# Graph network layer: edge messages, segment sums, and a gated recurrent update

A Trainium2 kernel in raw Bass, and a series of changes to it. Each change is traced through the code, then its result is given.

The kernel first normalises the node features in 14 batches, with the work split over VectorE, GpSimd and ScalarE. TensorE transposes each batch and multiplies it by part of `w1`, and SP stores the products in `p_rows`. It then walks 125 chunks of five edge groups: GpSimd gathers product rows, VectorE builds one-hot matrices from node indices, and TensorE forms pre-activations and segment sums that are added into `acc`. A gated recurrent update and a residual add follow two to three chunks behind and write `out`, and a flag can select a general path instead of the windowed one. Every hand-over between engines and DMAs is a counted semaphore, with one semaphore per group, set or batch parity where buffers rotate.

## The inputs

The reference program's inputs, by name, type and shape:

~~~text
x: float32 [12500, 128]
src: int32 [400000]
dst: int32 [400000]
edge_attr_32: float32 [400000, 32]
L0_gnn_w1: float32 [288, 128]
L0_gnn_b1: float32 [128]
L0_gnn_w2: float32 [128, 128]
L0_gnn_b2: float32 [128]
L0_gnn_w_ih: float32 [128, 384]
L0_gnn_b_ih: float32 [384]
L0_gnn_w_hh: float32 [128, 384]
L0_gnn_b_hh: float32 [384]
~~~

## The kernel

This version passes the check below. Parts that the changes do not touch are left out, as marked.

~~~python
from contextlib import ExitStack
import concourse.bass as bass
from concourse import mybir
ALU = mybir.AluOpType
ACT = mybir.ActivationFunctionType
AX = mybir.AxisListType
F32 = mybir.dt.float32
I32 = mybir.dt.int32
P = 128
EPS = 1e-05
N = 12500
NT = -(-N // P)
NPAD = NT * P
NB = 7
LOADS_AHEAD = 4
N_ZERO_DVE = N // 3
POOL_FROM = 2
ACT_FROM = 6
BATCHES = NT // NB
TAIL = N - (NT - 1) * P
assert BATCHES % 2 == 0 and BATCHES * NB == NT
E = 400000
T = 5
G = 5
GE = T * P
GROUPS = E // GE
CHUNKS = GROUPS // G
TILES = GROUPS * T
assert CHUNKS * G * GE == E
ED = 32
WB = P - ED
W = WB - 1
BMAX = N - W
FN = N // CHUNKS
assert FN * CHUNKS == N
LAG = 2
LN = LAG * FN
SETS = ((0, 1, 2), (3, 4))
NSETS = len(SETS)
SET_OF = {s: k for k, members in enumerate(SETS) for s in members}
STARTS = {members[0]: k for k, members in enumerate(SETS)}
ENDS = {members[-1]: k for k, members in enumerate(SETS)}
ONEHOT_PLACE = (0, 1, 2, 0, 1)
AHEAD = 3
PGAP = P + 4
PICKED = 3
PICKS_ACT = (32, 32, 32, 32, 0)
N_ACT = sum(PICKS_ACT)
assert N_ACT == P
IN_RANGE = "src holds node indices, 0 to N - 1"
BASE_IN_RANGE = "the window's base is a least node index, and a minimum holds it at BMAX"
D = 128
GATES = 3 * D
ROW = D + 4
def gather_tiles(s):
    return T - 1 if s == PICKED else T
def gnn_kernel(nc, x, src_cols, dst_cols, dst_rows, src_tiles, dst_tiles, ea_t, w1, b1, w2, b2, w_ih, b_ih, w_hh, b_hh, out):
    p_rows = nc.dram_tensor("p_rows", [NPAD, D], F32, kind="Internal").ap()
    base_f_dram = nc.dram_tensor("base_f_dram", [CHUNKS, NSETS], F32, kind="Internal").ap()
    base_i_dram = nc.dram_tensor("base_i_dram", [CHUNKS, NSETS], I32, kind="Internal").ap()
    q_rows = nc.dram_tensor("q_rows", [NPAD, D], F32, kind="Internal").ap()
    sum_rows = nc.dram_tensor("sum_rows", [NPAD, ROW], F32, kind="Internal").ap()
    with ExitStack() as ctx:
        def sb(name, shape, dt=F32):
            return ctx.enter_context(nc.sbuf_tensor(name, shape, dt))
        def sem(name):
            return ctx.enter_context(nc.semaphore(name))
        def sems(name, n):
            return [sem(f"{name}{i}") for i in range(n)]
# ... lines 70 to 74 left out
        SW = NB * D
# ... lines 76 to 85 left out
        wih_sb = low[:, at:at + GATES]
        at += GATES
        xn = [low[:, at + k * NB * D:at + (k + 1) * NB * D] for k in range(2)]
        at += 2 * NB * D
        hT_batch = [low[:, at + k * NB * D:at + (k + 1) * NB * D] for k in range(2)]
        at += 2 * NB * D
        base_i = low[ED:ED + 1, at:at + CHUNKS * NSETS].bitcast(I32)
        at += CHUNKS * NSETS
        assert at <= NPAD
        HALF = P // 2
        pick_act = [low[k * ED:k * ED + 1, 0:CHUNKS * HALF].bitcast(I32) for k in (2, 3)]
        dst_int = sb("dst_int", [P, G * T], I32)
        dst_rel = sb("dst_rel", [P, G * T])
        rows = sb("rows", [P, G, T, D])
        onehot = sb("onehot", [P, 1 + max(ONEHOT_PLACE), T, WB])
        base_bc = sb("base_bc", [P, CHUNKS * NSETS])
        lhs = sb("lhs", [P, G, T, PGAP])
        dst_row = sb("dst_row", [WB, G, GE], I32)
        node_at = sb("node_at", [P, CHUNKS * NSETS])
        iota_p = sb("iota_p", [P, 1])
# ... lines 106 to 157 left out
        ps = ctx.enter_context(nc.psum_tensor("ps", [P, 4096], F32))
# ... lines 159 to 185 left out
            "dst_rel_ready", "ones_set", "acc_zeroed", "deg_zeroed", "iota_kept"))
        idx_in, ea_in, dst_row_in, rows_in = (sems(n, G) for n in ("idx_in", "ea_in", "dst_row_in", "rows_in"))
        onehot_ready, lhs_ready, pre_ready = (sems(n, G) for n in ("onehot_ready", "lhs_ready", "pre_ready"))
        summed, message_ready, seg_ready = (sems(n, G) for n in ("summed", "message_ready", "seg_ready"))
        h_win_ready, q_ready, rhs_ready, acc_added, counted = (sems(n, NSETS) for n in (
            "h_win_ready", "q_ready", "rhs_ready", "acc_added", "counted"))
        gates_ready, rz_ready, n_pre_ready, cand_ready, upd_ready, back_ready, out_ready, x_fin_in, stored = (sem(n) for n in (
            "gates_ready", "rz_ready", "n_pre_ready", "cand_ready", "upd_ready", "back_ready", "out_ready", "x_fin_in", "stored"))
        fin_chain = sem("fin_chain")
        pick_in, picked_act = (sem(n) for n in ("pick_in", "picked_act"))
        g_zeroed, g_mask_set, g_scattered, g_chain, g_b1_in = (sem(n) for n in ("g_zeroed", "g_mask_set", "g_scattered", "g_chain", "g_b1_in"))
        g_h_ready, g_q_ready, g_q_copied, g_q_stored = (sem(n) for n in ("g_h_ready", "g_q_ready", "g_q_copied", "g_q_stored"))
        g_src_in, g_dst_in = (sem(n) for n in ("g_src_in", "g_dst_in"))
        g_gathered = sems("g_gathered", 3)
        g_bc_ready, g_bcT_ready, g_new_ready = (sem(n) for n in ("g_bc_ready", "g_bcT_ready", "g_new_ready"))
        g_ea_in, g_pre_ready, g_summed, g_message_ready, g_seg_ready = (v[0] for v in (ea_in, pre_ready, summed, message_ready, seg_ready))
        g_sums_in, g_sumsT_ready, g_sumsT_kept = (sem(n) for n in ("g_sums_in", "g_sumsT_ready", "g_sumsT_kept"))
        block = ctx.enter_context(nc.Block())
        def wait(eng, s, value):
            if not (isinstance(value, int) and value <= 0):
                eng.wait_ge(s, value)
        def before(c, s, back):
            c2, s2 = (c, s - back) if s >= back else (c - 1, s - back + G)
            return None if isinstance(c, int) and c2 < 0 else (c2, s2)
        def after(c, s, ahead):
            return (c, s + ahead) if s + ahead < G else (c + 1, s + ahead - G)
        def exists(group):
            return group is not None and not (isinstance(group[0], int) and group[0] >= CHUNKS)
        def onehot_holder(c, s):
            return before(c, s, next(b for b in range(1, G + 1) if ONEHOT_PLACE[(s - b) % G] == ONEHOT_PLACE[s]))
        def set_before(c, k):
            c2, k2 = (c, k - 1) if k else (c - 1, NSETS - 1)
            return None if isinstance(c, int) and c2 < 0 else (c2, k2)
        def over_chunks(eng, body, first=0):
            for c in range(first, LAG + 2):
                body(c)
            with eng.Fori(LAG + 2, CHUNKS - 1) as c:
                body(c)
            body(CHUNKS - 1)
        def finishing(c):
            known = isinstance(c, int)
            return (c - LAG if not known or LAG <= c < CHUNKS else None, c - LAG - 1 if not known or c > LAG else None)
# ... lines 228 to 239 left out
        def _(sp):
            def load_x(k, par):
                xv = x[0:(NT - 1) * P, :].rearrange("(n p) f -> p n f", p=P)
                sp.dma_start(xt[:, bass.ds(k * NB, NB), :], xv[:, bass.ds(k * NB, NB), :]).then_inc(x_in[par], 16)
            pv = p_rows.rearrange("(n p) f -> p n f", p=P)
            def store(i, par):
                sp.wait_ge(p_copied[par], i + 1)
                sp.dma_start(pv[:, bass.ds((i * 2 + par) * NB, NB), :], stage[par]).then_inc(p_stored[par], 16)
            def load_next(i, par):
                sp.wait_ge(x_in[par], i * 16)
                load_x(i * 2 + par, par)
            load_x(0, 0)
            load_x(1, 1)
            sp.dma_start(w1_src, w1[0:D, :]).then_inc(w1_in, 16)
            for i in range(1, LOADS_AHEAD):
                for par in range(2):
                    load_next(i, par)
            sp.wait_ge(pad_zeroed, 1)
            sp.dma_start(xt[0:TAIL, NT - 1, :], x[(NT - 1) * P:N, :]).then_inc(x_tail_in, 16)
            sp.dma_start(rhs[WB:P, :, :], w1[2 * D:2 * D + ED, :].unsqueeze(1).to_broadcast([ED, NSETS, D])).then_inc(weights_in, 16)
            sp.dma_start(rhs[W:WB, :, :], b1.unsqueeze(0).unsqueeze(0).to_broadcast([1, NSETS, D])).then_inc(weights_in, 16)
            sp.dma_start(w1_dst[:], w1[D:2 * D, :]).then_inc(weights_in, 16)
            sp.dma_start(w2_sb, w2).then_inc(weights_in, 16)
            sp.dma_start(wih_sb, w_ih).then_inc(weights_in, 16)
            sp.dma_start(whh_sb[:], w_hh).then_inc(weights_in, 16)
            sp.dma_start(dst_nat, dst_rows).then_inc(dstn_in, 16)
            sp.dma_start(w1_keep[:], w1[0:D, :]).then_inc(weights_in, 16)
            turns = BATCHES // 2 - LOADS_AHEAD
            with sp.Fori(0, turns - 1) as i:
                for par in range(2):
                    load_next(i + LOADS_AHEAD, par)
                    store(i, par)
            i = turns - 1
            load_next(i + LOADS_AHEAD, 0)
            store(i, 0)
            k = BATCHES - 1
            sp.wait_ge(x_in[1], k // 2 * 16)
            xv = x[0:(NT - 1) * P, :].rearrange("(n p) f -> p n f", p=P)
            sp.dma_start(xt[:, k * NB:NT - 1, :], xv[:, k * NB:NT - 1, :]).then_inc(x_in[1], 16)
            store(i, 1)
            def load_indices(c, s):
                wait(sp, rows_in[s], c * (16 * gather_tiles(s)))
                sp.dma_start(idx[:, s, :], src_cols[bass.ds(c * (G * P) + s * P, P), :]).then_inc(idx_in[s], 16)
            for s in range(G):
                load_indices(0, s)
            with sp.Fori(turns, BATCHES // 2) as i:
                for par in range(2):
                    store(i, par)
            def load_destinations(c):
                wait(sp, dst_rel_ready, c)
                sp.dma_start(dst_int[:], dst_cols[:, bass.ds(c * (G * T), G * T)]).then_inc(dst_in, 16)
            def load_group(c, s):
                wait(sp, lhs_ready[s], c)
                sp.dma_start(dst_row[:, s, :], dst_rows[bass.ds(c, 1), s * GE:(s + 1) * GE].to_broadcast([WB, GE])).then_inc(dst_row_in[s], 16)
                wait(sp, pre_ready[s], c)
                sp.dma_start(lhs[WB:P, s, :, 0:P],
                             ea_t[:, bass.ds(c * (G * GE) + s * GE, GE)].rearrange("f (t p) -> f t p", t=T)).then_inc(ea_in[s], 16)
            def chunk(c):
                for s in range(G):
# ... lines 299 to 305 left out
            def fast():
# ... lines 307 to 309 left out
                sp.wait_ge(acc_zeroed, 2)
                for par in range(2):
                    sp.wait_ge(p_stored[par], BATCHES // 2 * 16)
                    sp.wait_ge(hT_kept[par], BATCHES // 2)
                sp.dma_start(deg[0:1, 0:N], acc[0:1, 0:N]).then_inc(deg_zeroed, 16)
                sp.wait_ge(ranges_ready, 1)
                sp.wait_ge(w2ih_copied, 2)
                tile = PICKED * T + T - 1
                nodes = src_tiles.rearrange("(c k) p -> k c p", k=G * T)[tile:tile + 1, :, :]
                for k, row in enumerate(pick_act):
                    sp.dma_start(row.rearrange("o (c e) -> o c e", e=HALF), nodes[:, :, k * HALF:(k + 1) * HALF]).then_inc(pick_in, 16)
                over_chunks(sp, chunk)
            def general():
                for s in range(G):
                    sp.wait_ge(rows_in[s], 16 * gather_tiles(s))
                sp.dma_start(g_b1, b1.unsqueeze(0)).then_inc(g_b1_in, 16)
                with sp.Fori(0, NT) as j:
                    sp.wait_ge(g_q_copied, j + 1)
                    sp.dma_start(q_rows[bass.ds(j * P, P), :], g_q).then_inc(g_q_stored, 16)
                with sp.Fori(0, TILES) as t:
                    sp.wait_ge(g_scattered, t * 16 + 16)
                    sp.dma_start(g_src, src_tiles[bass.ds(t, 1), :].rearrange("o p -> p o")).then_inc(g_src_in, 16)
                    sp.dma_start(g_dst, dst_tiles[bass.ds(t, 1), :].rearrange("o p -> p o")).then_inc(g_dst_in, 16)
                    sp.dma_start(lhs[WB:P, 0, 0, 0:P], ea_t[:, bass.ds(t * P, P)]).then_inc(g_ea_in, 16)
                sp.wait_ge(g_scattered, TILES * 16 + 16)
                def load_sums(j):
                    wait(sp, g_sumsT_ready, j)
                    sp.dma_start(g_sum, sum_rows[bass.ds(j * P, P), :]).then_inc(g_sums_in, 16)
                load_sums(0)
                with sp.Fori(1, NT) as j:
                    load_sums(j)
            choose(sp, fast, general)
        @block.gpsimd
        def _(pool):
# ... lines 344 to 350 left out
            nc.gpsimd.affine_select(out=ident[:], in_=ident[:], compare_op=ALU.not_equal, fill=1.0, base=0,
                                    pattern=[[-1, P]], channel_multiplier=1).then_inc(consts_ready, 1)
            def normalise(i, par, first):
                pool.wait_ge(shift_ready[par], i + 1)
                if not first:
                    pool.wait_ge(xT_ready[par], i)
                k = ACT_FROM - POOL_FROM
                xr = acc[:, bass.ds((i * 2 + par) * (NB * D) + POOL_FROM * D, k * D)].rearrange("p (n f) -> p n f", f=D)
                y = xn[par][:, POOL_FROM * D:ACT_FROM * D].rearrange("p (n f) -> p n f", f=D)
                scale, offset = (v[:, par, POOL_FROM:ACT_FROM].unsqueeze(2).to_broadcast([P, k, D]) for v in (rstd, shift))
                nc.gpsimd.tensor_tensor(y, xr, scale, ALU.mult).then_inc(scaled[par], 1)
                pool.wait_ge(scaled[par], i + 1)
                nc.gpsimd.tensor_tensor(y, y, offset, ALU.add).then_inc(xn_pool_ready[par], 1)
# ... lines 364 to 368 left out
            for par in range(2):
                pool.wait_ge(p_stored[par], BATCHES // 2 * 16)
            arrived_reg = pool.alloc_register("indices_arrived")
            def chunk(c):
# ... lines 373 to 376 left out
                for s in range(G):
                    pool.wait_ge(p_stored[1], BATCHES // 2 * 16)
                    pool.wait_ge(idx_in[s], arrived)
                    wait(pool, seg_ready[s], c)
                    for t in range(gather_tiles(s)):
                        pool.indirect_dma_start(
# ... lines 383 to 385 left out
            def general():
                for s in range(G):
                    pool.wait_ge(rows_in[s], 16 * gather_tiles(s))
                nc.gpsimd.memset(g_zero, 0.0).then_inc(g_zeroed, 1)
                nc.gpsimd.memset(g_one, 1.0).then_inc(g_zeroed, 1)
                nc.gpsimd.memset(g_earlier, 1.0).then_inc(g_zeroed, 1)
                pool.wait_ge(g_zeroed, 3)
                nc.gpsimd.affine_select(out=g_earlier, in_=g_earlier, compare_op=ALU.is_gt, fill=0.0, base=0,
                                        pattern=[[-1, P]], channel_multiplier=1).then_inc(g_mask_set, 1)
                pool.wait_ge(g_q_stored, NT * 16)
                pool.dma_start(sum_rows.rearrange("(n p) f -> p n f", p=P),
                               g_zero.unsqueeze(1).to_broadcast([P, NT, ROW])).then_inc(g_scattered, 16)
                arrived = pool.alloc_register("tile_arrived")
                with pool.Fori(0, TILES) as t:
                    pool.reg_add(arrived, t * 16, 16)
                    pool.wait_ge(p_stored[1], BATCHES // 2 * 16)
                    pool.wait_ge(g_src_in, arrived)
                    pool.wait_ge(g_dst_in, arrived)
                    pool.wait_ge(g_scattered, arrived)
                    for gathered, (buffer, table, index) in zip(g_gathered, ((g_p, p_rows, g_src), (g_q, q_rows, g_dst), (g_sum, sum_rows, g_dst))):
                        pool.indirect_dma_start(out=buffer, out_offset=None, in_=table[:, :],
                                                in_offset=bass.IndirectOffsetOnAxis(ap=index, axis=0)).then_inc(gathered, 16)
                    pool.reg_add(arrived, t, 1)
                    pool.wait_ge(flag_ready, 1)
                    pool.wait_ge(g_new_ready, arrived)
                    pool.indirect_dma_start(out=sum_rows[:, :], out_offset=bass.IndirectOffsetOnAxis(ap=g_out_idx, axis=0),
                                            in_=g_new, in_offset=None, bounds_check=NPAD - 1,
                                            oob_is_err=False).then_inc(g_scattered, 16)
            choose(pool, lambda: over_chunks(pool, chunk, 1), general)
        @block.scalar
        def _(act):
            act.dma_start(b2_col[:], b2.unsqueeze(1)).then_inc(bias_in, 16)
            act.dma_start(bih_col[:], b_ih).then_inc(bias_in, 16)
            act.dma_start(bhh_col[:], b_hh).then_inc(bias_in, 16)
            act.wait_ge(eps_set, 1)
            nc.scalar.activation(table_load[:], eps_col[:], ACT.Sqrt)
            def deviation(i, par):
                act.wait_ge(aggr_done[par], i + 1)
                nc.scalar.activation(std[:, par, :], mv[:, par, :, 1], ACT.Sqrt, bias=eps_col[:]).then_inc(std_ready[par], 1)
            def normalise(i, par, first):
                act.wait_ge(shift_ready[par], i + 1)
                if not first:
                    act.wait_ge(xT_ready[par], i)
                for t in range(ACT_FROM, NB):
                    last = nc.scalar.activation(xn[par][:, t * D:(t + 1) * D],
                                                acc[:, bass.ds((i * 2 + par) * (NB * D) + t * D, D)], ACT.Identity,
                                                bias=shift[:, par, t:t + 1], scale=rstd[:, par, t:t + 1])
                last.then_inc(xn_act_ready[par], 1)
            def relu_tiles(i, par, first):
                act.wait_ge(xT_ready[par], i + 1)
                if not first:
                    act.wait_ge(p_ready[par], i)
                nc.scalar.activation(hT_batch[par], xT_ps[par], ACT.Relu).then_inc(hT_ready[par], 1)
                nc.scalar.activation(hT[:, bass.ds((i * 2 + par) * (NB * D), NB * D)], xT_ps[par], ACT.Relu).then_inc(hT_kept[par], 1)
            def copy_products(i, par, first):
                act.wait_ge(p_ready[par], i + 1)
                if not first:
                    act.wait_ge(p_stored[par], i * 16)
                nc.scalar.copy(stage[par].rearrange("p n f -> p (n f)"), p_ps[par]).then_inc(p_copied[par], 1)
            def turn(i, first):
                deviation(i, 1)
                normalise(i, 0, False)
# ... lines 448 to 483 left out
            act.dma_start(base_i, base_i_dram.rearrange("(o c) g -> o (c g)", o=1)).then_inc(base_i_in, 16)
            act.dma_start(base_bc[:], base_f_dram.rearrange("(o c) g -> o (c g)", o=1).to_broadcast([P, CHUNKS * NSETS])).then_inc(base_bc_in, 16)
            act.wait_ge(consts_ready, 1)
            nc.scalar.copy(acc[:, N_ZERO_DVE:N], zero_col[:].to_broadcast([P, N - N_ZERO_DVE])).then_inc(acc_zeroed, 1)
            act.wait_ge(base_i_in, 16)
            for par in range(2):
                act.wait_ge(hT_kept[par], BATCHES // 2)
            def copy_window(c, k):
                b = nc.values_load(base_i[0:1, bass.ds(c * NSETS + k, 1)], (mybir.EngineType.Activation,), min_val=0, max_val=BMAX,
                                   skip_runtime_bounds_check_because=BASE_IN_RANGE)
                old = set_before(c, k)
                if old:
                    act.wait_ge(q_ready[old[1]], old[0] + 1)
                nc.scalar.copy(h_win[:], hT[:, bass.ds(b, W)]).then_inc(h_win_ready[k], 1)
            def copy_q(c, k):
                act.wait_ge(q_ready[k], c + 1)
                wait(act, pre_ready[SETS[k][-1]], c)
                nc.scalar.copy(rhs[0:W, k, :], q_ps).then_inc(rhs_ready[k], 1)
            def load_picks(c, s):
                if isinstance(c, int) and c == 0:
                    act.wait_ge(pick_in, 32)
                _, nodes = nc.values_load_multi_w_load_instructions(
                    pick_act[s // 2][0:1, bass.ds(c * HALF + sum(PICKS_ACT[:s]) % HALF, PICKS_ACT[s])], (mybir.EngineType.Activation,),
                    min_val=0, max_val=N - 1, skip_runtime_bounds_check_because=IN_RANGE)
                return nodes
            def pick_columns(c, s, nodes):
                wait(act, pre_ready[PICKED], c)
                for e, node in enumerate(nodes, sum(PICKS_ACT[:s])):
                    last = nc.scalar.copy(picked[:, e:e + 1], hT[:, bass.ds(node, 1)])
                last.then_inc(picked_act, 1)
            def relu_message(c, s):
                act.wait_ge(summed[s], c + 1)
                m = rows[:, s, 0:gather_tiles(s), :]
                nc.scalar.activation(m, m, ACT.Relu).then_inc(message_ready[s], 1)
                if s == PICKED:
                    nc.scalar.activation(rows[:, s, T - 1, :], pre_ps[s % 2][:, (T - 1) * D:GE], ACT.Relu).then_inc(message_ready[s], 1)
            def load_x_fin(n):
                wait(act, out_ready, n)
                act.dma_start(x_fin[:], x[bass.ds(n * FN, FN), :]).then_inc(x_fin_in, 16)
            def gate_activations(n):
                act.wait_ge(gates_ready, n + 1)
                wait(act, upd_ready, n)
                for g in range(2):
                    last = nc.scalar.activation(rz[:, g, :], gate_ps[:, g, :], ACT.Sigmoid, bias=brz_col[:, g:g + 1])
                last.then_inc(rz_ready, 1)
            def candidate(n):
                act.wait_ge(n_pre_ready, n + 1)
                nc.scalar.activation(cand[:], cand[:], ACT.Tanh, bias=bih_col[:, 2:3]).then_inc(cand_ready, 1)
            def store(n):
                act.wait_ge(out_ready, n + 1)
                act.dma_start(out[bass.ds(n * FN, FN), :], out_fin[:]).then_inc(stored, 16)
# ... lines 535 to 554 left out
            def chunk(c):
                for s in range(G):
                    step(c, s)
# ... lines 558 to 585 left out
            def general():
                for s in range(G):
                    act.wait_ge(rows_in[s], 16 * gather_tiles(s))
                def q_tile(j):
                    wait(act, g_q_ready, j)
                    nc.scalar.copy(g_bc, hT[:, bass.ds(j * P, P)]).then_inc(g_h_ready, 1)
                    wait(act, g_q_stored, j * 16)
                    act.wait_ge(g_q_ready, j + 1)
                    nc.scalar.copy(g_q, seg_ps[:, 0:D]).then_inc(g_q_copied, 1)
                q_tile(0)
                with act.Fori(1, NT) as j:
                    q_tile(j)
                with act.Fori(0, TILES) as t:
                    act.wait_ge(g_summed, t + 1)
                    nc.scalar.activation(g_p, g_p, ACT.Relu).then_inc(g_message_ready, 1)
                with act.Fori(0, NT) as j:
                    act.wait_ge(g_sumsT_ready, j + 1)
                    nc.scalar.copy(acc[:, bass.ds(j * P, P)], seg_ps[:, 0:P])
                    nc.scalar.copy(deg[0:1, bass.ds(j * P, P)], gate_ps1[0:1, 0:P]).then_inc(g_sumsT_kept, 1)
                over_fin(act, fin)
                act.wait_ge(stored, CHUNKS * 16)
            choose(act, fast, general)
        @block.vector
        def _(dve):
# ... lines 610 to 615 left out
            turn_reg = dve.alloc_register("turn")
            def statistics(i, par, first):
                turn = 1
                if not first:
# ... lines 620 to 629 left out
                last.then_inc(aggr_done[par], 1)
            def scales(i, par, first):
                if not first:
                    dve.wait_ge(xn_pool_ready[par], i)
                dve.wait_ge(std_ready[par], i + 1)
                nc.vector.reciprocal(rstd[:, par, :], std[:, par, :]).then_inc(rstd_done[par], 1)
                dve.wait_ge(rstd_done[par], i + 1)
                nc.vector.scalar_tensor_tensor(out=shift[:, par, :], in0=mv[:, par, :, 0], scalar=-1.0, in1=rstd[:, par, :],
                                               op0=ALU.mult, op1=ALU.mult).then_inc(shift_ready[par], 1)
            def normalise(i, par, first):
                if not first:
                    dve.wait_ge(xT_ready[par], i)
                for t in range(POOL_FROM):
                    last = nc.vector.tensor_scalar(xn[par][:, t * D:(t + 1) * D],
                                                   acc[:, bass.ds((i * 2 + par) * (NB * D) + t * D, D)],
                                                   mv[:, par, t, 0:1], rstd[:, par, t:t + 1], ALU.subtract, ALU.mult)
                last.then_inc(xn_dve_ready[par], 1)
# ... lines 647 to 658 left out
                statistics(i + 1, 0, False)
                normalise(i, 1, False)
                scales(i + 1, 0, False)
            i = BATCHES // 2 - 1
            dve.wait_ge(x_tail_in, 16)
            statistics(i, 1, False)
            normalise(i, 0, False)
            scales(i, 1, False)
            normalise(i, 1, False)
            dve.wait_ge(dstn_in, 16)
            for k, members in enumerate(SETS):
                dn = dst_nat[:, members[0] * GE:(members[-1] + 1) * GE]
                nc.vector.tensor_reduce(gmin[0:CHUNKS, k:k + 1], dn, AX.X, ALU.min)
                last = nc.vector.tensor_reduce(gmax[0:CHUNKS, k:k + 1], dn, AX.X, ALU.max)
            link(last)
            link(nc.vector.tensor_scalar(base_f[0:CHUNKS, :], gmin[0:CHUNKS, :], float(BMAX), None, ALU.min))
            nc.vector.tensor_copy(base_n[0:CHUNKS, :], base_f[0:CHUNKS, :]).then_inc(ranges_ready, 1)
            link(nc.vector.tensor_tensor(gmax[0:CHUNKS, :], gmax[0:CHUNKS, :], base_f[0:CHUNKS, :], ALU.subtract))
            nc.vector.tensor_reduce(viol[0:CHUNKS, 0:1], gmax[0:CHUNKS, :], AX.X, ALU.max)
# ... lines 678 to 682 left out
            for par in range(2):
                dve.wait_ge(xT_ready[par], BATCHES // 2)
            nc.vector.memset(acc[:, 0:N_ZERO_DVE], 0.0).then_inc(acc_zeroed, 1)
            dve.wait_ge(bias_in, 48)
# ... lines 687 to 689 left out
            nc.vector.tensor_scalar(node_at[:], base_bc[:], iota_p[:], None, ALU.add).then_inc(ones_set, 1)
            nc.vector.memset(lhs[2 * ED:WB, :, :, 0:P], 1.0).then_inc(ones_set, 1)
            dve.wait_ge(hT_kept[0], BATCHES // 2)
            nc.vector.tensor_copy(iota_ps, iota_w[:]).then_inc(iota_kept, 1)
            dve.wait_ge(ones_set, 2)
            dve.wait_ge(iota_kept, 1)
            def relative(c):
                dve.wait_ge(dst_in, c * 16 + 16)
                wait(dve, onehot_ready[G - 1], c)
                for k, members in enumerate(SETS):
                    tiles = slice(members[0] * T, (members[-1] + 1) * T)
                    last = nc.vector.tensor_scalar(dst_rel[:, tiles], dst_int[:, tiles], base_bc[:, bass.ds(c * NSETS + k, 1)], None,
                                                   ALU.subtract)
                last.then_inc(dst_rel_ready, 1)
            def build_onehot(c, s):
                user = onehot_holder(c, s)
                if user:
                    dve.wait_ge(seg_ready[user[1]], user[0] + 1)
                dve.wait_ge(dst_rel_ready, c + 1)
                nc.vector.tensor_tensor(onehot[:, ONEHOT_PLACE[s], :, 0:W],
                                        dst_rel[:, s * T:(s + 1) * T].unsqueeze(2).to_broadcast([P, T, W]),
                                        iota_ps.unsqueeze(1).to_broadcast([P, T, W]), ALU.is_equal).then_inc(onehot_ready[s], 1)
            def build_lhs(c, s):
                dve.wait_ge(dst_row_in[s], c * 16 + 16)
                wait(dve, pre_ready[s], c)
                wait(dve, counted[SET_OF[s]], c)
                nc.vector.tensor_scalar(lhs[0:W, s, :, 0:P], dst_row[0:W, s, :].rearrange("w (t p) -> w t p", t=T),
                                        node_at[0:W, bass.ds(c * NSETS + SET_OF[s], 1)], 0.0, ALU.is_equal, ALU.add,
                                        accum_out=count[0:W, s:s + 1]).then_inc(lhs_ready[s], 1)
            def sum_counts(c, k):
                members = SETS[k]
                for s in members:
                    dve.wait_ge(lhs_ready[s], c + 1)
                wait(dve, seg_ready[members[-1]], c)
                nc.vector.tensor_reduce(set_count[0:W, k:k + 1], count[0:W, members[0]:members[-1] + 1], AX.X, ALU.add).then_inc(counted[k], 1)
            def add_pre(c, s):
                k = gather_tiles(s)
                dve.wait_ge(pre_ready[s], c + 1)
                dve.wait_ge(rows_in[s], c * (16 * k) + 16 * k)
                r = rows[:, s, 0:k, :].rearrange("p t f -> p (t f)")
                nc.vector.tensor_tensor(r, r, pre_ps[s % 2][:, 0:k * D], ALU.add).then_inc(summed[s], 1)
            def add_segments(c, k):
                b = nc.values_load(base_i[0:1, bass.ds(c * NSETS + k, 1)], (mybir.EngineType.DVE,), min_val=0, max_val=BMAX,
                                   skip_runtime_bounds_check_because=BASE_IN_RANGE)
                dve.wait_ge(seg_ready[SETS[k][-1]], c + 1)
# ... lines 735 to 755 left out
            def residual(n):
                dve.wait_ge(back_ready, n + 1)
                dve.wait_ge(x_fin_in, n * 16 + 16)
                wait(dve, stored, n * 16)
                nc.vector.tensor_tensor(out_fin[:], x_fin[:], back_ps, ALU.add).then_inc(out_ready, 1)
            def step(c, s):
# ... lines 762 to 769 left out
                    add_pre(*old)
                if exists((c, s)):
                    build_lhs(c, s)
                    if s in ENDS:
                        sum_counts(c, ENDS[s])
                if s != 1 and old:
                    add_pre(*old)
                if old:
                    build_onehot(*old)
                if s == 1 and exists((c, s)):
                    relative(c)
                if s == 1 and ending is not None:
                    candidate_pre(ending)
                if s == 2 and ending is not None:
                    update(ending)
                if s == 3 and ending is not None:
                    residual(ending)
            def chunk(c):
                for s in range(G):
                    step(c, s)
# ... lines 790 to 793 left out
            def finish_last():
# ... lines 795 to 800 left out
                dve.wait_ge(cand_ready, n + 1)
                nc.vector.tensor_tensor(last_upd, hT[:, N - LN:N], last_cand, ALU.subtract).then_inc(fin_chain, 1)
                dve.wait_ge(rz_ready, n + 2)
                dve.wait_ge(fin_chain, n * 3 + 2)
# ... lines 805 to 824 left out
            def general():
                dve.wait_ge(g_mask_set, 1)
                dve.wait_ge(g_q_stored, NT * 16)
                nc.vector.memset(g_new, 0.0)
                with dve.Fori(0, TILES) as t:
                    step = [0]
                    steps = 8
                    def then(ins):
                        step[0] += 1
                        ins.then_inc(g_chain, 1)
                        dve.wait_ge(g_chain, t * steps + step[0])
                    dve.wait_ge(g_dst_in, t * 16 + 16)
                    then(nc.vector.tensor_copy(g_dstf, g_dst))
                    nc.vector.tensor_copy(g_bc, g_dstf.to_broadcast([P, P])).then_inc(g_bc_ready, 1)
                    dve.wait_ge(g_bcT_ready, t + 1)
                    then(nc.vector.tensor_scalar(g_eq, g_dst_ps, g_dstf, None, ALU.is_equal))
                    then(nc.vector.tensor_reduce(g_count, g_eq, AX.X, ALU.add))
                    then(nc.vector.tensor_tensor(g_dup, g_eq, g_earlier, ALU.mult))
                    then(nc.vector.tensor_reduce(g_isdup, g_dup, AX.X, ALU.max))
                    then(nc.vector.scalar_tensor_tensor(out=g_outf, in0=g_isdup, scalar=float(2 * NPAD), in1=g_dstf,
                                                        op0=ALU.mult, op1=ALU.add))
                    then(nc.vector.tensor_copy(g_out_idx, g_outf))
                    dve.wait_ge(g_pre_ready, t + 1)
                    for gathered in g_gathered:
                        dve.wait_ge(gathered, t * 16 + 16)
                    then(nc.vector.tensor_tensor(g_p, g_p, pre_ps[0][:, 0:D], ALU.add))
                    assert step[0] == steps
                    nc.vector.tensor_tensor(g_p, g_p, g_q, ALU.add).then_inc(g_summed, 1)
                    nc.vector.tensor_tensor(g_new[:, D:D + 1], g_sum[:, D:D + 1], g_count, ALU.add)
                    dve.wait_ge(g_seg_ready, t + 1)
                    nc.vector.tensor_tensor(g_new[:, 0:D], g_sum[:, 0:D], seg_ps[:, 0:D], ALU.add).then_inc(g_new_ready, 1)
                over_fin(dve, fin)
# ... lines 857 to 861 left out
        def _(pe):
            pe.wait_ge(consts_ready, 1)
            pe.wait_ge(w1_in, 16)
            def transpose_rows(i, par, first):
                pe.wait_ge(xn_dve_ready[par], i + 1)
                pe.wait_ge(xn_pool_ready[par], i + 1)
# ... lines 868 to 872 left out
                last.then_inc(xT_ready[par], 1)
            def products(i, par, first):
                pe.wait_ge(hT_ready[par], i + 1)
                if not first:
# ... lines 877 to 895 left out
            for par in range(2):
                pe.wait_ge(hT_kept[par], BATCHES // 2)
                pe.wait_ge(p_copied[par], BATCHES // 2)
            pe.wait_ge(weights_in, 16 * 7)
            nc.tensor.transpose(setup_ps[:, 0:D], w2_sb, ident[:]).then_inc(w2T_ready, 1)
            pe.wait_ge(w2T_copied, 1)
            nc.tensor.matmul(setup_ps[:, 0:GATES], w2T, wih_sb, start=True, stop=True).then_inc(w2ih_ready, 1)
            pe.wait_ge(w2ih_copied, 1)
            pe.wait_ge(bias_in, 48)
            nc.tensor.matmul(setup_ps[0:1, 0:GATES], b2_col[:], wih_sb, start=True, stop=True).then_inc(w2ih_ready, 1)
            pe.wait_ge(w2ih_copied, 2)
            pe.wait_ge(viol_ready, 1)
            nc.tensor.transpose(violT_ps, viol[0:CHUNKS, 2:3], ident[0:CHUNKS, 0:CHUNKS]).then_inc(violT_ready, 1)
            def window_product(c, k):
# ... lines 910 to 912 left out
                pe.wait_ge(h_win_ready[k], c + 1)
                nc.tensor.matmul(q_ps, h_win[:], w1_dst[:], start=True, stop=True).then_inc(q_ready[k], 1)
            def pre_activation(c, s):
                old = before(c, s, {0: 1, 1: 3}.get(s, 2))
                if old and old[1] == PICKED:
                    pe.wait_ge(message_ready[PICKED], old[0] * 2 + 2)
                elif old:
                    pe.wait_ge(summed[old[1]], old[0] + 1)
                k = SET_OF[s]
                pe.wait_ge(rhs_ready[k], c + 1)
                pe.wait_ge(lhs_ready[s], c + 1)
                pe.wait_ge(ea_in[s], c * 16 + 16)
                for t in range(T):
                    gathered = t < gather_tiles(s)
                    last = nc.tensor.matmul(pre_ps[s % 2][:, t * D:(t + 1) * D], lhs[:, s, t, 0:P],
                                            rhs[:, k, :], start=True, stop=gathered)
                    if not gathered:
                        pe.wait_ge(picked_act, (c + 1) * sum(n > 0 for n in PICKS_ACT))
                        last = nc.tensor.matmul(pre_ps[s % 2][:, t * D:(t + 1) * D], picked[:], w1_keep[:], start=False, stop=True)
                last.then_inc(pre_ready[s], 1)
            def segment_sums(c, s):
                k = SET_OF[s]
                pe.wait_ge(onehot_ready[s], c + 1)
                pe.wait_ge(message_ready[s], c * 2 + 2 if s == PICKED else c + 1)
                old = set_before(c, k)
                if s in STARTS and old:
                    pe.wait_ge(acc_added[old[1]], old[0] * 2 + 2)
# ... lines 940 to 947 left out
            def gates(n):
                if not (isinstance(n, int) and n == 0):
                    wait(pe, out_ready, n)
                a, d, h = (v[:, bass.ds(n * FN, FN)] for v in (acc, deg, hT))
                for g in range(3):
# ... lines 953 to 955 left out
                    if g < 2:
                        nc.tensor.matmul(gate_ps[:, g, :], whh_sb[:, cols], h, start=False, stop=True)
                nc.tensor.matmul(gate_ps[:, 3, :], whh_sb[:, 2 * D:3 * D], h, start=True, stop=True).then_inc(gates_ready, 1)
            def back(n):
                pe.wait_ge(upd_ready, n + 1)
                nc.tensor.transpose(back_ps, upd[:], ident[:]).then_inc(back_ready, 1)
            def step(c, s):
# ... lines 963 to 975 left out
                if s == 4 and n is not None:
                    pe.wait_ge(acc_added[NSETS - 1], c * 2)
                    gates(n)
            def chunk(c):
# ... lines 980 to 984 left out
            def fast():
# ... lines 986 to 991 left out
                back(CHUNKS - LAG - 1)
                pe.wait_ge(rhs_ready[NSETS - 1], CHUNKS)
                pe.wait_ge(summed[G - 2], CHUNKS)
                pe.wait_ge(summed[G - 1], CHUNKS)
# ... lines 996 to 1000 left out
                segment_sums(c, G - 1)
                pe.wait_ge(acc_added[NSETS - 1], CHUNKS * 2)
                a, d = acc[:, N - LN:N], deg[0:1, N - LN:N]
                for g in (2, 0, 1):
# ... lines 1005 to 1015 left out
            def general():
                pe.wait_ge(g_zeroed, 3)
                pe.wait_ge(g_b1_in, 16)
                def q_tile(j):
                    pe.wait_ge(g_h_ready, j + 1)
                    wait(pe, g_q_copied, j)
                    nc.tensor.matmul(seg_ps[:, 0:D], g_bc, w1_dst[:], start=True, stop=False)
                    nc.tensor.matmul(seg_ps[:, 0:D], g_one, g_b1, start=False, stop=True).then_inc(g_q_ready, 1)
                q_tile(0)
                with pe.Fori(1, NT) as j:
                    q_tile(j)
                with pe.Fori(0, TILES) as t:
                    pe.wait_ge(g_bc_ready, t + 1)
                    nc.tensor.transpose(g_dst_ps, g_bc, ident[:]).then_inc(g_bcT_ready, 1)
                    pe.wait_ge(g_ea_in, t * 16 + 16)
                    nc.tensor.matmul(pre_ps[0][:, 0:D], lhs[WB:P, 0, 0, 0:P], rhs[WB:P, 0, :], start=True,
                                     stop=True).then_inc(g_pre_ready, 1)
                    pe.wait_ge(g_message_ready, t + 1)
                    nc.tensor.matmul(seg_ps[:, 0:D], g_eq, g_p, start=True, stop=True).then_inc(g_seg_ready, 1)
                def transpose_sums(j):
                    pe.wait_ge(g_sums_in, j * 16 + 16)
                    wait(pe, g_sumsT_kept, j)
                    nc.tensor.transpose(seg_ps[:, 0:P], g_sum[:, 0:D], ident[:])
                    nc.tensor.transpose(gate_ps1, g_sum[:, D:D + 1], ident[:]).then_inc(g_sumsT_ready, 1)
                transpose_sums(0)
                with pe.Fori(1, NT) as j:
                    transpose_sums(j)
                pe.wait_ge(g_sumsT_kept, NT)
                over_fin(pe, fin)
            choose(pe, fast, general)
_OUTS = [((N, D), "float32")]
def kernel(**inputs):
# ... lines 1048 to 1068 left out
    for name, a in laid.items():
        arrays[f"in_{name}_dram"] = a
        args.append(nc.dram_tensor(f"in_{name}_dram", a.shape, _mybir.dt.from_np(a.dtype), kind="ExternalInput").ap())
    for i, (shape, dtype) in enumerate(_OUTS):
        dt = _mybir.dt.from_np(_np.dtype(dtype))
        args.append(nc.dram_tensor(f"out_{i}_dram", shape, dt, kind="ExternalOutput").ap())
# ... lines 1075 to 1078 left out
~~~

## The check

Each version is built for the chip and then run in the instruction-level simulator with its race detector on. The run must end, and the outputs must be finite and agree with the reference within bounds. A version can fail by a data race (a PSUM bank conflict among them), a semaphore race, a deadlock, NaN or inf, wrong values, a read of memory that it has not written, or a refusal by the build. The simulator fills memory that was never written with NaN and refuses most reads of bytes that still belong to an earlier tile.

## Change 1, to the kernel above

~~~diff
--- before.py
+++ after.py
@@ -282,9 +282,28 @@
                 sp.dma_start(idx[:, s, :], src_cols[bass.ds(c * (G * P) + s * P, P), :]).then_inc(idx_in[s], 16)
             for s in range(G):
                 load_indices(0, s)
-            with sp.Fori(turns, BATCHES // 2) as i:
-                for par in range(2):
-                    store(i, par)
+            part = G * GE // LOADS_AHEAD
+            def load_ranges(k):
+                sp.dma_start(dst_nat[:, k * part:(k + 1) * part], dst_rows[:, k * part:(k + 1) * part]).then_inc(dstn_in, 16)
+            store(turns + 0, 0)
+            load_ranges(0)
+            load_ranges(1)
+            store(turns + 0, 1)
+            sp.dma_start(rhs[WB:P, :, :], w1[2 * D:2 * D + ED, :].unsqueeze(1).to_broadcast([ED, NSETS, D])).then_inc(weights_in, 16)
+            sp.dma_start(rhs[W:WB, :, :], b1.unsqueeze(0).unsqueeze(0).to_broadcast([1, NSETS, D])).then_inc(weights_in, 16)
+            store(turns + 1, 0)
+            load_ranges(2)
+            store(turns + 1, 1)
+            sp.dma_start(w1_dst[:], w1[D:2 * D, :]).then_inc(weights_in, 16)
+            sp.dma_start(w2_sb, w2).then_inc(weights_in, 16)
+            store(turns + 2, 0)
+            load_ranges(3)
+            store(turns + 2, 1)
+            sp.dma_start(wih_sb, w_ih).then_inc(weights_in, 16)
+            sp.dma_start(whh_sb[:], w_hh).then_inc(weights_in, 16)
+            store(turns + 3, 0)
+            store(turns + 3, 1)
+            sp.dma_start(w1_keep[:], w1[0:D, :]).then_inc(weights_in, 16)
             def load_destinations(c):
                 wait(sp, dst_rel_ready, c)
                 sp.dma_start(dst_int[:], dst_cols[:, bass.ds(c * (G * T), G * T)]).then_inc(dst_in, 16)
~~~

The change unrolls the last `store` turns on SP and issues among them seven weight loads and four `load_ranges` pieces of `dst_nat`, while the earlier loads of the same buffers stay. Two things are to be checked: whether the wait for `dstn_in` at 16 covers every write of `dst_nat` that `tensor_reduce` reads, and whether `weights_in` at `16 * 7` covers every load into the weight buffers.

The kept line `sp.dma_start(dst_nat, dst_rows).then_inc(dstn_in, 16)` adds 16, and each of the four `load_ranges` pieces adds 16 more, so five transfers take `dstn_in` to 80. `turns` is 3, and the pieces are issued behind stores that need `p_copied[0]` at 4, 5 and 6, with no wait on `dstn_in` ahead of them. VectorE awaits only `dve.wait_ge(dstn_in, 16)`, after its last `normalise`.

The Trainium skill's DMA page says that completion is not FIFO per issuing engine and that transfers sharing a semaphore can fill each other's count. Sixteen may therefore come from the full load or from pieces of 800 of the 3200 columns, and pieces may still be writing `dst_nat` under `tensor_reduce`. The wait does not single out one producer, which is a semaphore race.

Seven kept and seven new loads take `weights_in` to 224, and `16 * 7` is half of that, the same fault. TensorE reaches that wait only after `hT_kept` is 7, which follows VectorE's last `normalise`, and VectorE's next instruction after that is the wait on `dstn_in`.

Verdict: it fails with a semaphore race.

Result: the version failed with a semaphore race.

~~~text
SemaphoreRace: DVE (I-7445) waits for semaphore $104 dstn_in >= 16, which can be met by SP (I-75) (incremented it to 16) and also by SP (I-165) (incremented it to 64): on hardware the wait may pass after either.
~~~

## Change 2, to the kernel above

~~~diff
--- before.py
+++ after.py
@@ -44,9 +44,10 @@
 AHEAD = 3
 PGAP = P + 4
 PICKED = 3
-PICKS_ACT = (32, 32, 32, 32, 0)
-N_ACT = sum(PICKS_ACT)
-assert N_ACT == P
+PICKS_DVE = (8, 8, 8, 8, 0)
+PICKS_ACT = (24, 24, 24, 24, 0)
+N_DVE, N_ACT = sum(PICKS_DVE), sum(PICKS_ACT)
+assert N_DVE + N_ACT == P
 IN_RANGE = "src holds node indices, 0 to N - 1"
 BASE_IN_RANGE = "the window's base is a least node index, and a minimum holds it at BMAX"
 D = 128
@@ -92,8 +93,8 @@
         base_i = low[ED:ED + 1, at:at + CHUNKS * NSETS].bitcast(I32)
         at += CHUNKS * NSETS
         assert at <= NPAD
-        HALF = P // 2
-        pick_act = [low[k * ED:k * ED + 1, 0:CHUNKS * HALF].bitcast(I32) for k in (2, 3)]
+        pick_dve = low[2 * ED:2 * ED + 1, 0:CHUNKS * N_DVE].bitcast(I32)
+        pick_act = low[3 * ED:3 * ED + 1, 0:CHUNKS * N_ACT].bitcast(I32)
         dst_int = sb("dst_int", [P, G * T], I32)
         dst_rel = sb("dst_rel", [P, G * T])
         rows = sb("rows", [P, G, T, D])
@@ -192,7 +193,7 @@
         gates_ready, rz_ready, n_pre_ready, cand_ready, upd_ready, back_ready, out_ready, x_fin_in, stored = (sem(n) for n in (
             "gates_ready", "rz_ready", "n_pre_ready", "cand_ready", "upd_ready", "back_ready", "out_ready", "x_fin_in", "stored"))
         fin_chain = sem("fin_chain")
-        pick_in, picked_act = (sem(n) for n in ("pick_in", "picked_act"))
+        pick_in, picked_dve, picked_act = (sem(n) for n in ("pick_in", "picked_dve", "picked_act"))
         g_zeroed, g_mask_set, g_scattered, g_chain, g_b1_in = (sem(n) for n in ("g_zeroed", "g_mask_set", "g_scattered", "g_chain", "g_b1_in"))
         g_h_ready, g_q_ready, g_q_copied, g_q_stored = (sem(n) for n in ("g_h_ready", "g_q_ready", "g_q_copied", "g_q_stored"))
         g_src_in, g_dst_in = (sem(n) for n in ("g_src_in", "g_dst_in"))
@@ -316,8 +317,8 @@
                 sp.wait_ge(w2ih_copied, 2)
                 tile = PICKED * T + T - 1
                 nodes = src_tiles.rearrange("(c k) p -> k c p", k=G * T)[tile:tile + 1, :, :]
-                for k, row in enumerate(pick_act):
-                    sp.dma_start(row.rearrange("o (c e) -> o c e", e=HALF), nodes[:, :, k * HALF:(k + 1) * HALF]).then_inc(pick_in, 16)
+                for row, first, last in ((pick_dve, 0, N_DVE), (pick_act, N_DVE, P)):
+                    sp.dma_start(row.rearrange("o (c e) -> o c e", e=last - first), nodes[:, :, first:last]).then_inc(pick_in, 16)
                 over_chunks(sp, chunk)
             def general():
                 for s in range(G):
@@ -503,7 +504,7 @@
                 if isinstance(c, int) and c == 0:
                     act.wait_ge(pick_in, 32)
                 _, nodes = nc.values_load_multi_w_load_instructions(
-                    pick_act[s // 2][0:1, bass.ds(c * HALF + sum(PICKS_ACT[:s]) % HALF, PICKS_ACT[s])], (mybir.EngineType.Activation,),
+                    pick_act[0:1, bass.ds(c * N_ACT + sum(PICKS_ACT[:s]), PICKS_ACT[s])], (mybir.EngineType.Activation,),
                     min_val=0, max_val=N - 1, skip_runtime_bounds_check_because=IN_RANGE)
                 return nodes
             def pick_columns(c, s, nodes):
@@ -722,6 +723,18 @@
                     dve.wait_ge(lhs_ready[s], c + 1)
                 wait(dve, seg_ready[members[-1]], c)
                 nc.vector.tensor_reduce(set_count[0:W, k:k + 1], count[0:W, members[0]:members[-1] + 1], AX.X, ALU.add).then_inc(counted[k], 1)
+            def load_picks(c, s):
+                if isinstance(c, int) and c == 0:
+                    dve.wait_ge(pick_in, 32)
+                _, nodes = nc.values_load_multi_w_load_instructions(
+                    pick_dve[0:1, bass.ds(c * N_DVE + sum(PICKS_DVE[:s]), PICKS_DVE[s])], (mybir.EngineType.DVE,),
+                    min_val=0, max_val=N - 1, skip_runtime_bounds_check_because=IN_RANGE)
+                return nodes
+            def pick_columns(c, s, nodes):
+                wait(dve, pre_ready[PICKED], c)
+                for e, node in enumerate(nodes, sum(PICKS_DVE[:s])):
+                    last = nc.vector.tensor_copy(picked[:, e:e + 1], hT[:, bass.ds(node, 1)])
+                last.then_inc(picked_dve, 1)
             def add_pre(c, s):
                 k = gather_tiles(s)
                 dve.wait_ge(pre_ready[s], c + 1)
@@ -776,6 +789,8 @@
                     add_pre(*old)
                 if old:
                     build_onehot(*old)
+                if exists((c, s)) and PICKS_DVE[s]:
+                    pick_columns(c, s, load_picks(c, s))
                 if s == 1 and exists((c, s)):
                     relative(c)
                 if s == 1 and ending is not None:
@@ -927,6 +942,7 @@
                     last = nc.tensor.matmul(pre_ps[s % 2][:, t * D:(t + 1) * D], lhs[:, s, t, 0:P],
                                             rhs[:, k, :], start=True, stop=gathered)
                     if not gathered:
+                        pe.wait_ge(picked_dve, (c + 1) * sum(n > 0 for n in PICKS_DVE))
                         pe.wait_ge(picked_act, (c + 1) * sum(n > 0 for n in PICKS_ACT))
                         last = nc.tensor.matmul(pre_ps[s % 2][:, t * D:(t + 1) * D], picked[:], w1_keep[:], start=False, stop=True)
                 last.then_inc(pre_ready[s], 1)
~~~

The change splits the 128 picked columns between VectorE and ScalarE, 32 and 96 per chunk, with a new semaphore `picked_dve`. Two things are to be checked: whether all that VectorE awaits before `pick_columns` in `step(c, 3)` is issued on TensorE ahead of the `picked_dve` wait, and whether the two `pick_columns` loops together write each column of `picked` once, each from its own node.

`pick_columns` on VectorE awaits `pre_ready[PICKED]` at c, which TensorE gives in chunk c - 1. `build_lhs(c, 3)`, earlier in the same step, awaits that value too, and TensorE awaits its `lhs_ready[3]` ahead of `picked_dve`. The new copies add no TensorE dependence of their own.

VectorE's loop starts at `sum(PICKS_DVE[:s])` and writes columns 0-7, 8-15, 16-23 and 24-31. ScalarE's loop still starts at `sum(PICKS_ACT[:s])`, now 0, 24, 48 and 72, and writes columns 0 to 95. Columns 0 to 31 thus have two writers. In chunk 0 the wait on `pre_ready` has value 0 and is not emitted, and `pick_in` counts SP's loads, not the other engine's copies. Column 0 of `picked` is written by both engines in either order: a data race.

There is a second fault: neither loop reaches columns 96 to 127, and `pick_act` begins at node 32 while ScalarE's columns begin at 0. It would show in the matmul on `picked[:]`, which runs only after `picked_dve` reaches 4, behind the colliding writes.

Verdict: it fails with a data race.

Result: the version failed with a data race.

~~~text
RaceCondition: Single-core race (core 0)
WRITE(picked) without proper synchronization with prior op WRITE(picked) which is Activation instruction #85, but this WRITE is only synchronized with Activation instructions through #82.
Prior Instruction I-1389 : ACT TensorCopy out=[dt.float32@picked_set:[[128, 128], [1, 1]]] in=[dt.float32@hT_set:R[Activation_tmp_1392][[12544, 128], [1, 1]]] 
Current Instruction I-6170 : DVE TensorCopy out=[dt.float32@picked_set:[[128, 128], [1, 1]]] in=[dt.float32@hT_set:R[DVE_tmp_6173][[12544, 128], [1, 1]]] 
~~~

## Change 3, to the kernel above

This one passes the check and is taken as given; a later change starts from it.

~~~diff
--- before.py
+++ after.py
@@ -192,7 +192,7 @@
         gates_ready, rz_ready, n_pre_ready, cand_ready, upd_ready, back_ready, out_ready, x_fin_in, stored = (sem(n) for n in (
             "gates_ready", "rz_ready", "n_pre_ready", "cand_ready", "upd_ready", "back_ready", "out_ready", "x_fin_in", "stored"))
         fin_chain = sem("fin_chain")
-        pick_in, picked_act = (sem(n) for n in ("pick_in", "picked_act"))
+        pick_in, picked_dve, picked_act = (sem(n) for n in ("pick_in", "picked_dve", "picked_act"))
         g_zeroed, g_mask_set, g_scattered, g_chain, g_b1_in = (sem(n) for n in ("g_zeroed", "g_mask_set", "g_scattered", "g_chain", "g_b1_in"))
         g_h_ready, g_q_ready, g_q_copied, g_q_stored = (sem(n) for n in ("g_h_ready", "g_q_ready", "g_q_copied", "g_q_stored"))
         g_src_in, g_dst_in = (sem(n) for n in ("g_src_in", "g_dst_in"))
~~~

## Change 4, on top of change 3

This one passes the check and is taken as given; later changes start from it.

~~~diff
--- before.py
+++ after.py
@@ -44,9 +44,10 @@
 AHEAD = 3
 PGAP = P + 4
 PICKED = 3
-PICKS_ACT = (32, 32, 32, 32, 0)
-N_ACT = sum(PICKS_ACT)
-assert N_ACT == P
+PICKS_DVE = (8, 8, 8, 8, 0)
+PICKS_ACT = (24, 24, 24, 24, 0)
+N_DVE, N_ACT = sum(PICKS_DVE), sum(PICKS_ACT)
+assert N_DVE + N_ACT == P
 IN_RANGE = "src holds node indices, 0 to N - 1"
 BASE_IN_RANGE = "the window's base is a least node index, and a minimum holds it at BMAX"
 D = 128
@@ -92,8 +93,8 @@
         base_i = low[ED:ED + 1, at:at + CHUNKS * NSETS].bitcast(I32)
         at += CHUNKS * NSETS
         assert at <= NPAD
-        HALF = P // 2
-        pick_act = [low[k * ED:k * ED + 1, 0:CHUNKS * HALF].bitcast(I32) for k in (2, 3)]
+        pick_dve = low[2 * ED:2 * ED + 1, 0:CHUNKS * N_DVE].bitcast(I32)
+        pick_act = low[3 * ED:3 * ED + 1, 0:CHUNKS * N_ACT].bitcast(I32)
         dst_int = sb("dst_int", [P, G * T], I32)
         dst_rel = sb("dst_rel", [P, G * T])
         rows = sb("rows", [P, G, T, D])
@@ -316,8 +317,8 @@
                 sp.wait_ge(w2ih_copied, 2)
                 tile = PICKED * T + T - 1
                 nodes = src_tiles.rearrange("(c k) p -> k c p", k=G * T)[tile:tile + 1, :, :]
-                for k, row in enumerate(pick_act):
-                    sp.dma_start(row.rearrange("o (c e) -> o c e", e=HALF), nodes[:, :, k * HALF:(k + 1) * HALF]).then_inc(pick_in, 16)
+                for row, first, last in ((pick_dve, 0, N_DVE), (pick_act, N_DVE, P)):
+                    sp.dma_start(row.rearrange("o (c e) -> o c e", e=last - first), nodes[:, :, first:last]).then_inc(pick_in, 16)
                 over_chunks(sp, chunk)
             def general():
                 for s in range(G):
@@ -503,12 +504,12 @@
                 if isinstance(c, int) and c == 0:
                     act.wait_ge(pick_in, 32)
                 _, nodes = nc.values_load_multi_w_load_instructions(
-                    pick_act[s // 2][0:1, bass.ds(c * HALF + sum(PICKS_ACT[:s]) % HALF, PICKS_ACT[s])], (mybir.EngineType.Activation,),
+                    pick_act[0:1, bass.ds(c * N_ACT + sum(PICKS_ACT[:s]), PICKS_ACT[s])], (mybir.EngineType.Activation,),
                     min_val=0, max_val=N - 1, skip_runtime_bounds_check_because=IN_RANGE)
                 return nodes
             def pick_columns(c, s, nodes):
                 wait(act, pre_ready[PICKED], c)
-                for e, node in enumerate(nodes, sum(PICKS_ACT[:s])):
+                for e, node in enumerate(nodes, N_DVE + sum(PICKS_ACT[:s])):
                     last = nc.scalar.copy(picked[:, e:e + 1], hT[:, bass.ds(node, 1)])
                 last.then_inc(picked_act, 1)
             def relu_message(c, s):
@@ -722,6 +723,18 @@
                     dve.wait_ge(lhs_ready[s], c + 1)
                 wait(dve, seg_ready[members[-1]], c)
                 nc.vector.tensor_reduce(set_count[0:W, k:k + 1], count[0:W, members[0]:members[-1] + 1], AX.X, ALU.add).then_inc(counted[k], 1)
+            def load_picks(c, s):
+                if isinstance(c, int) and c == 0:
+                    dve.wait_ge(pick_in, 32)
+                _, nodes = nc.values_load_multi_w_load_instructions(
+                    pick_dve[0:1, bass.ds(c * N_DVE + sum(PICKS_DVE[:s]), PICKS_DVE[s])], (mybir.EngineType.DVE,),
+                    min_val=0, max_val=N - 1, skip_runtime_bounds_check_because=IN_RANGE)
+                return nodes
+            def pick_columns(c, s, nodes):
+                wait(dve, pre_ready[PICKED], c)
+                for e, node in enumerate(nodes, sum(PICKS_DVE[:s])):
+                    last = nc.vector.tensor_copy(picked[:, e:e + 1], hT[:, bass.ds(node, 1)])
+                last.then_inc(picked_dve, 1)
             def add_pre(c, s):
                 k = gather_tiles(s)
                 dve.wait_ge(pre_ready[s], c + 1)
@@ -776,6 +789,8 @@
                     add_pre(*old)
                 if old:
                     build_onehot(*old)
+                if exists((c, s)) and PICKS_DVE[s]:
+                    pick_columns(c, s, load_picks(c, s))
                 if s == 1 and exists((c, s)):
                     relative(c)
                 if s == 1 and ending is not None:
@@ -927,6 +942,7 @@
                     last = nc.tensor.matmul(pre_ps[s % 2][:, t * D:(t + 1) * D], lhs[:, s, t, 0:P],
                                             rhs[:, k, :], start=True, stop=gathered)
                     if not gathered:
+                        pe.wait_ge(picked_dve, (c + 1) * sum(n > 0 for n in PICKS_DVE))
                         pe.wait_ge(picked_act, (c + 1) * sum(n > 0 for n in PICKS_ACT))
                         last = nc.tensor.matmul(pre_ps[s % 2][:, t * D:(t + 1) * D], picked[:], w1_keep[:], start=False, stop=True)
                 last.then_inc(pre_ready[s], 1)
~~~

## Change 5, on top of change 4

~~~diff
--- before.py
+++ after.py
@@ -257,14 +257,6 @@
                     load_next(i, par)
             sp.wait_ge(pad_zeroed, 1)
             sp.dma_start(xt[0:TAIL, NT - 1, :], x[(NT - 1) * P:N, :]).then_inc(x_tail_in, 16)
-            sp.dma_start(rhs[WB:P, :, :], w1[2 * D:2 * D + ED, :].unsqueeze(1).to_broadcast([ED, NSETS, D])).then_inc(weights_in, 16)
-            sp.dma_start(rhs[W:WB, :, :], b1.unsqueeze(0).unsqueeze(0).to_broadcast([1, NSETS, D])).then_inc(weights_in, 16)
-            sp.dma_start(w1_dst[:], w1[D:2 * D, :]).then_inc(weights_in, 16)
-            sp.dma_start(w2_sb, w2).then_inc(weights_in, 16)
-            sp.dma_start(wih_sb, w_ih).then_inc(weights_in, 16)
-            sp.dma_start(whh_sb[:], w_hh).then_inc(weights_in, 16)
-            sp.dma_start(dst_nat, dst_rows).then_inc(dstn_in, 16)
-            sp.dma_start(w1_keep[:], w1[0:D, :]).then_inc(weights_in, 16)
             turns = BATCHES // 2 - LOADS_AHEAD
             with sp.Fori(0, turns - 1) as i:
                 for par in range(2):
@@ -283,9 +275,28 @@
                 sp.dma_start(idx[:, s, :], src_cols[bass.ds(c * (G * P) + s * P, P), :]).then_inc(idx_in[s], 16)
             for s in range(G):
                 load_indices(0, s)
-            with sp.Fori(turns, BATCHES // 2) as i:
-                for par in range(2):
-                    store(i, par)
+            part = G * GE // LOADS_AHEAD
+            def load_ranges(k):
+                sp.dma_start(dst_nat[:, k * part:(k + 1) * part], dst_rows[:, k * part:(k + 1) * part]).then_inc(dstn_in, 16)
+            store(turns + 0, 0)
+            load_ranges(0)
+            load_ranges(1)
+            store(turns + 0, 1)
+            sp.dma_start(rhs[WB:P, :, :], w1[2 * D:2 * D + ED, :].unsqueeze(1).to_broadcast([ED, NSETS, D])).then_inc(weights_in, 16)
+            sp.dma_start(rhs[W:WB, :, :], b1.unsqueeze(0).unsqueeze(0).to_broadcast([1, NSETS, D])).then_inc(weights_in, 16)
+            store(turns + 1, 0)
+            load_ranges(2)
+            store(turns + 1, 1)
+            sp.dma_start(w1_dst[:], w1[D:2 * D, :]).then_inc(weights_in, 16)
+            sp.dma_start(w2_sb, w2).then_inc(weights_in, 16)
+            store(turns + 2, 0)
+            load_ranges(3)
+            store(turns + 2, 1)
+            sp.dma_start(wih_sb, w_ih).then_inc(weights_in, 16)
+            sp.dma_start(whh_sb[:], w_hh).then_inc(weights_in, 16)
+            store(turns + 3, 0)
+            store(turns + 3, 1)
+            sp.dma_start(w1_keep[:], w1[0:D, :]).then_inc(weights_in, 16)
             def load_destinations(c):
                 wait(sp, dst_rel_ready, c)
                 sp.dma_start(dst_int[:], dst_cols[:, bass.ds(c * (G * T), G * T)]).then_inc(dst_in, 16)
@@ -666,7 +677,7 @@
             normalise(i, 0, False)
             scales(i, 1, False)
             normalise(i, 1, False)
-            dve.wait_ge(dstn_in, 16)
+            dve.wait_ge(dstn_in, 16 * LOADS_AHEAD)
             for k, members in enumerate(SETS):
                 dn = dst_nat[:, members[0] * GE:(members[-1] + 1) * GE]
                 nc.vector.tensor_reduce(gmin[0:CHUNKS, k:k + 1], dn, AX.X, ALU.min)
~~~

The change moves SP's weight loads and the load of `dst_nat`, now four pieces, among the last `store` calls, and raises VectorE's wait for `dstn_in` to `16 * LOADS_AHEAD`. Two things are to be checked: whether the `load_ranges` pieces cover all of `dst_nat` and sum to the awaited `dstn_in` count, and whether every reader of the moved weights runs after `weights_in` reaches `16 * 7`.

`part` is 3200 // 4 = 800, and `load_ranges` is called once each with 0, 1, 2 and 3, so the pieces cover columns 0 to 3199. Each adds 16 to `dstn_in`; with the whole load gone the total is 64, exactly `16 * LOADS_AHEAD`. That value needs every increment, and the Trainium skill's DMA page ties the full increment to landed data. `load_ranges(3)` follows `store(turns + 2, 0)`, which needs `p_copied[0]` at 6, given by `copy_products` with `i` at 5. All of VectorE's statistics, scales and normalising stand ahead of its wait, so no circle closes.

Seven moved loads bring `weights_in` to 112, which is `16 * 7`. The last, `w1_keep`, follows a store needing `p_copied[1]` at 7; TensorE awaits that count ahead of `weights_in`, and `w1_src` arrives separately under `w1_in`. TensorE's products with `w2_sb`, `wih_sb`, `whh_sb`, `w1_dst`, `rhs` and `w1_keep` are queued behind the wait. Each destination already had to stay free from the old issue point to its reader's wait, and the new points lie inside that interval.

Verdict: it passes the check.

Result: the version passed the check.
